# A change to a kernel

A Trainium2 kernel in raw Bass. Each change is traced through the code before it is run; then its result is given, and at the end why.

## The inputs

The reference program's inputs, by name, type and shape:

~~~text
x: float32 [2, 512, 1024]
ctx_4096: float32 [2, 1024, 1024]
L0_attn_attn_qkvw: float32 [1024, 3072]
L0_attn_attn_qkvb: float32 [3072]
L0_attn_attn_ow: float32 [1024, 1024]
L0_attn_attn_ob: float32 [1024]
L0_xattn_x1_scale: float32 [1]
L0_xattn_x1_zp: float32 [1]
L0_xattn_x2_scale: float32 [1]
L0_xattn_x2_zp: float32 [1]
L0_ffn_W_base: float32 [1024, 1024]
L0_ffn_b_base: float32 [1024]
L0_ffn_W_router: float32 [8, 1024]
L0_ffn_A: float32 [8, 16, 1024]
L0_ffn_B: float32 [8, 1024, 16]
~~~

## The kernel

This version passes the check below. Parts that the changes do not touch are left out, as marked.

~~~python
import concourse.bass as bass
from concourse import mybir
from concourse.alu_op_type import AluOpType as ALU
from contextlib import ExitStack
def decoder_layer(nc, xT, x, wqkv, qkvb, ow, ob, ctx_in, scales, wbT, bb, art, bt, out):
    f32, f32r, bf16, f16, u32 = mybir.dt.float32, mybir.dt.float32r, mybir.dt.bfloat16, mybir.dt.float16, mybir.dt.uint32
    ACT = mybir.ActivationFunctionType
    AX = mybir.AxisListType.X
    P = 128
    H = x.shape[1]
    TOK = x.shape[0]
    NB = ctx_in.shape[0]
    S = TOK // NB
    KT = H // P
    HD = 32
    HPG = P // HD
    G = H // P
    QT = S // P
    NS = HPG * QT
    UNITS = G * NB
    SM_SCALE = float(HD) ** -0.5
    NE = 8
    ER = art.shape[2] - NE
# ... lines 24 to 33 left out
    with es:
# ... lines 35 to 38 left out
        big_hi = at("big_hi", 0, [P, NB, KT, S], f32r)
        big_lo = at("big_lo", 32, [P, NB, KT, S], f32r)
        big_raw = at("big_raw", 32, [P, NB, KT, S], f32)
        warm = at("warm", 140, [P, S], bf16)
        w_hi = at("w_hi", 64, [P, 3, KT, P], f32r)
        w_lo = at("w_lo", 76, [P, 3, KT, P], f32r)
        w_raw = at("w_raw", 88, [P, 3, KT, P], f32)
        q_hi = at("q_hi", 100, [P, S], f32r)
        q_lo = at("q_lo", 102, [P, S], f32r)
        k_hi = at("k_hi", 104, [P, S], f32r)
        k_lo = at("k_lo", 106, [P, S], f32r)
        qp = at("qp", 108, [P, 2, HPG, S], f32r)
        kp = at("kp", 124, [P, 2, HPG, S], f32r)
        probs = at("probs", 140, [P, HPG, QT, S], f32)
        v_nat = at("v_nat", 172, [P, 2, QT, P], f32)
        vT = at("vT", 176, [P, S], f32)
        l_col = at("l_col", 178, [P, 2, NS], f32)
        r_row = at("r_row", 178.25, [NS, P], f32)
        r_all = at("r_all", 186, [P, S], f32)
        ctxs = at("ctxs", 188, [P, S], f32)
# ... lines 59 to 62 left out
        c_raw = at("c_raw", 192, [P, H], f32)
        ob_sb = at("ob_sb", 200, [P, H], f32)
        c_q = at("c_q", 204, [P, H], bf16)
# ... lines 66 to 70 left out
        c_sum = at("c_sum", 182, [P, NB, H], f16)
# ... lines 72 to 77 left out
        c2 = at("c2", 64, [P, NB, KT, H], bf16)
# ... lines 79 to 83 left out
        quant = at("quant", 140, [P, H], f32)
        qtmp = at("qtmp", 132, [P, 2, H], f32)
        xres = at("xres", 124, [P, 2, H], f32)
        x1s = [at(f"x1s{q}", off, [P, H], f32) for q, off in enumerate((176, 172, 148, 152))]
        wb_raw = [at(f"wb_raw{h}", off, [P, KT, S], f32) for h, off in enumerate((156, 32))]
        wb_lo = [at(f"wb_lo{h}", off, [P, KT, S], f32r) for h, off in enumerate((156, 32))]
        wb_hi = [at(f"wb_hi{h}", off, [P, KT, S], f32r) for h, off in enumerate((64, 16))]
        corr = at("corr", 180, [P, NB, H], f32)
        c1 = at("c1", 188, [P, H], bf16)
        c1_sum = at("c1_sum", 191.75, [P, 2], f32)
        x2T = at("x2T", 0, [P, KT, P], f32)
        x2T_hi = [at(f"x2T_hi{q}", 4 + 4 * q, [P, KT, P], f32r) for q in range(2)]
        x2T_lo = [at(f"x2T_lo{q}", off, [P, KT, P], f32r) for q, off in enumerate((12, 104))]
        art_sb = at("art_sb", 108, [P, KT, ER + NE], f32)
        bt_hi = at("bt_hi", 100, [P, H], f32r)
        bt_lo = at("bt_lo", 144, [P, H], f32r)
        hw = at("hw", 120.5, [P, ER], f32)
        hwT_hi = at("hwT_hi", 121, [P, P], f32r)
        hwT_lo = at("hwT_lo", 121.5, [P, P], f32r)
        r3 = at("r3", 124, [P, 2, H], f32)
        bt_raw = at("bt_raw", 144, [P, H], f32)
        xb = at("xb", 180, [P, 2, H], f32)
        x2s = at("x2s", 192, [P, 2, H], f32)
        bb_sb = at("bb_sb", 200, [P, H], f32)
        banks = [es.enter_context(nc.psum_tensor(f"bank{i}", [P, 512], f32)) for i in range(8)]
# ... lines 109 to 114 stand in the diff
            return MAX[1] if isinstance(u, int) and u == UNITS - 2 else CTX
        out_banks = ((1, 7), (0, 2), (3, 4), (1, 7), (0, 2), (1, 7), (0, 2), (1, 7))
        sum_banks = ((5, 6), (0, 2))
        product_banks, c1_bank = (5, 6), 3
        base_banks, x2_banks, hidden_bank, hw_bank = ((0, 2), (1, 7)), (5, 6), 4, 3
        first_x2_banks = (0, 2)
        ctx_d = nc.dram_tensor("ctx_scratch", [H, TOK], f32).ap()
        c2_d = nc.dram_tensor("c2_scratch", [NB * KT, P, H], bf16).ap()
        x2_d = nc.dram_tensor("x2_scratch", [TOK, H], f32).ap()
        r_d = nc.dram_tensor("r_scratch", [NS, P], f32).ap()
        r_heads = r_d.rearrange("(j t) q -> j (t q)", t=QT)
        ow_v = ow.rearrange("(k p) n -> p k n", p=P)
        wb_v = wbT.rearrange("(k p) n -> p k n", p=P)
        ctx_v = ctx_d.rearrange("(k p) t -> p k t", p=P)
# ... lines 129 to 141 stand in the diff
        wv_in = es.enter_context(nc.semaphore("wv_in"))
        by_parity = {n: [es.enter_context(nc.semaphore(f"{n}_{q}")) for q in range(2)]
                     for n in ("a_in", "xr_in", "x2_in", "x2_out", "o_out")}
        packed = [es.enter_context(nc.semaphore(f"packed{j}")) for j in range(HPG)]
        block = es.enter_context(nc.Block())
        def steps_of(eng, step):
            step(0, 0, 0)
            step(1, 1, 0)
            step(2, 0, 1)
            step(3, 1, 1)
            with eng.Fori(2, G - 1) as g:
                step(2 * g, 0, g)
                step(2 * g + 1, 1, g)
            for s in range(UNITS - 2, UNITS + 2):
                step(s, s % 2, s // 2)
        def stages(s):
            if not isinstance(s, int):
# ... lines 159 to 162 left out
        def score_slot(n, second):
            return 6 + (34 * n + 14) // 15 if second else 2 + (38 * n + 14) // 15
        def transposed_slot(n, third):
            return 8 + (39 * n + 14) // 15 if third else 2 + 3 * n
        def raw_home(n):
            return n if n < 2 else 2 + n % 2
        def max_bank(s, n):
            return MAX[1 - n % 2] if isinstance(s, int) and s == UNITS else MAX[n % 3]
        def wait_alone(eng, semaphore, value):
            eng.wait_ge(semaphore, value)
            eng.sem_inc(sem["passed"], 1)
        def bank(i, lo=0, hi=512):
            return banks[i][:, lo:hi]
        @block.sync
        def _(sp):
            def load_x(b, k):
                sp.dma_start(big_raw[:, b, k], xT[k * P:(k + 1) * P, b * S:(b + 1) * S]).then_inc(big_in[b][k], 16)
# ... lines 180 to 187 stand in the diff
                load_x(1, k)
            for n in range(4):
                sp.dma_start(sc[:, n:n + 1], scales[n].rearrange("(a n) -> a n", a=1).to_broadcast([P, 1])).then_inc(sem["const_in"], 16)
            def pack(s, par, j, which):
                rows = slice(j * HD, (j + 1) * HD)
                if which == "q":
                    parts = ((qp, 0, q_hi), (qp, PACK_HI2, q_lo), (qp, PACK_LO, q_hi))
                else:
                    parts = ((kp, 0, k_hi), (kp, PACK_HI2, k_hi), (kp, PACK_LO, k_lo))
                if not isinstance(s, int) or s >= 2:
                    sp.wait_ge(sem["st_mm"], NS * (s - 2) + QT * (j + 1))
                for dst, row, src in parts:
                    sp.dma_start(dst[row:row + HD, par, j, :].bitcast(f32), src[rows, :].bitcast(f32)).then_inc(packed[j], 16)
            def load_ow(h, projected):
                sp.wait_ge(sem["proj_done"], projected)
                for k in range(0, KT, KT // 2):
                    sp.dma_start(big_raw[:, h, k:k + KT // 2], ow_v[:, k:k + KT // 2, h * S:(h + 1) * S]).then_inc(big_in[h][k], 16)
            def load_c2(b):
                sp.wait_ge(sem["c2_out"], 16 * KT * (b + 1))
# ... lines 207 to 214 left out
            def store_context(u, q, gu):
                wait_alone(sp, sem["ctx_ok"], u + 1)
                sp.dma_start(ctx_d[bass.ds(gu * P, P), q * S:(q + 1) * S], ctxs[:, :]).then_inc(sem["ctx_out"], 16)
# ... lines 218 to 222 left out
            def spread_recip(u):
# ... lines 224 to 226 left out
                for j in range(HPG):
                    sp.dma_start(r_all[j * HD:(j + 1) * HD, :], r_heads[j:j + 1, :].to_broadcast([HD, S])).then_inc(sem["r_in"], 16)
# ... lines 229 to 233 left out
            def step(s, par, g):
                proj, maxima, finish = stages(s)
                if proj:
                    if not isinstance(s, int) or s >= 1:
                        wait_alone(sp, sem["ctxq_ok"], s)
                    sp.dma_start(c_raw[:, :], ctx_tiles[bass.ds(s, 1)].rearrange("a p n -> (a p) n")).then_inc(sem["ctxq_in"], 16)
                begin = isinstance(s, int) and s == 0
                def load_w():
# ... lines 242 to 244 left out
                    sp.dma_start(w_raw[:].rearrange("p a k c -> p (a k c)"), wq_v[bass.ds(g + 1, 1)].rearrange("a p n -> (a p) n")).then_inc(sem["w_in"], 16)
# ... lines 246 to 256 left out
                if isinstance(s, int) and s == UNITS - 1:
                    sp.wait_ge(sem["w_split"], 3 * G - 1 + FIRST)
                    sp.wait_ge(sem["ctx_out"], 16 * (UNITS - 3))
# ... lines 260 to 266 left out
                    wait_alone(sp, sem["lo_ok"], 2 * s + 2)
                    if not begin:
                        pack(s, par, 0, "k")
                        pack(s, par, 1, "k")
                    if 2 not in early:
                        pack(s, par, 2, "q")
                if maxima:
                    store_shift(s, par)
                if isinstance(s, int) and s >= UNITS - 2:
                    load_ow(s + 2 - UNITS, 3 * s + 3)
                if proj:
                    pack(s, par, 2, "k")
                    if 3 not in early:
                        pack(s, par, 3, "q")
                    pack(s, par, 3, "k")
                    if begin:
                        load_w()
                if proj:
# ... lines 285 to 291 stand in the diff
            step(3, 1, 1)
            with sp.Fori(2, G - 1) as g:
                step(2 * g, 0, g)
                step(2 * g + 1, 1, g)
            step(UNITS - 2, 0, G - 1)
            step(UNITS - 1, 1, G - 1)
            def load_residual(n):
                q = n % 2
                if n >= 2:
                    sp.wait_ge(sem["r1_ok"], n - 1)
                sp.dma_start(xres[:, q, :], x[n * P:(n + 1) * P, :]).then_inc(by_parity["xr_in"][q], 16)
            def store_x2(n):
                sp.wait_ge(sem["x2_ok"], n + 1)
                sp.dma_start(x2_d[n * P:(n + 1) * P, :], qtmp[:, n % 2, :]).then_inc(by_parity["x2_out"][n % 2], 16)
            def load_x2(n, par):
                if not isinstance(n, int) or n >= 2:
                    sp.wait_ge(sem["xb_ok"], n - 1)
                    wait_alone(sp, sem["xt_mm"], n - 1)
# ... lines 310 to 312 left out
            def store(n, par):
                wait_alone(sp, sem["o_ok"], n + 1)
# ... lines 315 to 332 left out
            sp.wait_ge(sem["ctx_out"], 16 * (UNITS - 1))
            load_tile(4)
            sp.wait_ge(sem["a_mm"], 2)
            load_c2(1)
            load_tile(5)
            load_residual(4)
            for k in range(KT):
                sp.dma_start(wb_raw[0][:, k], wbT[k * P:(k + 1) * P, 0:S]).then_inc(sem["wb_in"], 16)
            sp.dma_start(bt_raw[:, :], bt).then_inc(sem["bt_in"], 16)
            load_tile(6)
            load_residual(5)
            store_x2(0)
            load_tile(7)
            store_x2(1)
            load_x2(0, 0)
            load_residual(6)
            store_x2(2)
            load_x2(1, 1)
            load_residual(7)
            store_x2(3)
# ... lines 353 to 359 stand in the diff
            store_x2(4)
            store_x2(5)
            load_x2(2, 0)
            load_x2(3, 1)
            store(0, 0)
            store_x2(6)
            store(1, 1)
            store_x2(7)
            for q in range(2):
                sp.wait_ge(by_parity["x2_out"][q], 16 * NT // 2)
            with sp.Fori(2, NT // 2) as i:
                load_x2(2 * i, 0)
                store(2 * i - 2, 0)
                load_x2(2 * i + 1, 1)
                store(2 * i - 1, 1)
            store(NT - 2, 0)
            for done, cols in (("o_second", slice(LAST_ACT, H)), ("o_first", slice(0, LAST_ACT))):
                sp.wait_ge(sem[done], 1)
                sp.dma_start(out[(NB * S - P):NB * S, cols], r3[:, 1, cols]).then_inc(by_parity["o_out"][1], 16)
# ... lines 379 to 381 left out
        def _(pe):
# ... lines 383 to 388 left out
            def out_group(n, h, k):
# ... lines 390 to 409 left out
                if n == 0:
                    pe.wait_ge(sem["ow_lo"], h * KT + k + 1)
# ... lines 412 to 418 left out
            def step(s, par, g):
# ... lines 420 to 422 left out
                def transpose_v():
# ... lines 424 to 428 left out
                    if isinstance(s, int) and s == 1:
                        pe.wait_ge(sem["const_ok"], 1)
# ... lines 431 to 433 left out
                def project(n):
# ... lines 435 to 459 left out
                    mm = split_mm(dst, (w_hi[:, piece, k, :], w_lo[:, piece, k, :]),
# ... lines 461 to 488 left out
                def score_t(n):
                    j, t = n // QT, n % QT
                    if n == 0:
                        pe.wait_ge(sem["shift_in"], 32 * (s - 1))
                        if isinstance(s, int) and s == 2:
                            pe.wait_ge(sem["plus_ok"], 1)
# ... lines 495 to 544 left out
                if first:
                    pe.wait_ge(sem["warm_ok"], 1)
# ... lines 547 to 574 left out
            def column_sums(b):
                pe.wait_ge(sem["ctx_added"], UNITS // NB * (b + 1))
# ... lines 577 to 593 left out
            def context_product(m):
# ... lines 595 to 601 left out
                if m == NT - 1:
                    pe.wait_ge(sem["xt_ok"], 2)
                for h in range(2):
                    for k in range(KT):
                        mm = nc.tensor.matmul(bank(product_banks[h]), c1T[:, m % 2, k, :], c2[:, m // (NT // 2), k, h * 512:(h + 1) * 512],
                                              start=(k == 0), stop=(k == KT - 1))
                mm.then_inc(sem["b_mm"], 1)
            def transpose_x2(n, par, i):
                pe.wait_ge(by_parity["x2_in"][par], 16 * (i + 1))
                if isinstance(n, int) and n == 0:
                    pe.wait_ge(sem["r1_ok"], NT - 1)
                    into = first_x2_banks
                else:
                    pe.wait_ge(sem["xt_ok"], n)
                    into = x2_banks
                    if isinstance(n, int) and n <= 2:
                        pe.wait_ge(sem["t_ok"], NT - 2 + n)
                for k in range(KT):
                    mm = nc.tensor.transpose(bank(into[k // 4], (k % 4) * P, (k % 4 + 1) * P), x2s[:, par, k * P:(k + 1) * P], ident[:, :])
                mm.then_inc(sem["xt_mm"], 1)
# ... lines 622 to 628 stand in the diff
                    mm = nc.tensor.matmul(banks[hidden_bank][:, 0:ER + NE], x2T[:, k, :], art_sb[:, k, :], start=(k == 0), stop=(k == KT - 1))
                mm.then_inc(sem["h_mm"], 1)
            def base(n, par, h):
                if h == 0:
                    pe.wait_ge(sem["xtlo_ok"], n + 1)
                    if not isinstance(n, int) or n >= 2:
                        pe.wait_ge(sem["r3_ok"], n - 1)
                    elif n == 1:
                        pe.wait_ge(sem["r1_ok"], NT)
                for k in range(KT):
                    if isinstance(n, int) and n == 0:
                        pe.wait_ge(sem["wb_lo_odd" if k % 2 else "wb_lo_even"], h * KT // 2 + k // 2 + 1)
                    split_mm(bank(base_banks[par][h]), (x2T_hi[par][:, k, :], x2T_lo[par][:, k, :]),
                             (wb_hi[h][:, k], wb_lo[h][:, k]), k, -1)
            def last_quarters(n, par):
                for q in range(2):
                    dst = banks[x2_banks[q]][:, 0:256]
                    cols = slice(q * 256, (q + 1) * 256)
                    bt_cols = slice(512 + q * 256, 768 + q * 256)
                    for k in range(KT):
                        if q == 0 and k == 4:
                            experts(n, par, (0,))
                        split_mm(dst, (x2T_hi[par][:, k, :], x2T_lo[par][:, k, :]),
                                 (wb_hi[1][:, k, cols], wb_lo[1][:, k, cols]), k, -1)
# ... lines 653 to 663 left out
            def experts(n, par, halves=(0, 1)):
                pe.wait_ge(sem["hwtlo_ok"], n + 1)
                if isinstance(n, int) and n == 0:
                    pe.wait_ge(sem["bt_ok"], 1)
# ... lines 668 to 712 left out
            for h in range(2):
                out_project(7, h)
            transpose_c1(6)
            transpose_x2(0, 0, 0)
            context_product(5)
            hidden(0)
            context_product(6)
            last_step(0, 0, 0, True)
            last_step(1, 1, 0, True)
            with pe.Fori(1, NT // 2 - 1) as i:
                last_step(2 * i, 0, i, True)
                last_step(2 * i + 1, 1, i, True)
            last_step(NT - 2, 0, NT // 2 - 1, True)
            last_step(NT - 1, 1, NT // 2 - 1, False)
        @block.scalar
        def _(act):
            def split_x(b, ks):
# ... lines 730 to 735 stand in the diff
            act.wait_ge(wv_in, 16)
            for half in (slice(0, KT // 2), slice(KT // 2, KT)):
                nc.scalar.activation(w_hi[:, 2, half].rearrange("p k c -> p (k c)"), w_raw[:, 2, half].rearrange("p k c -> p (k c)"), ACT.Identity).then_inc(sem["wv_hi"], 1)
            def step(s, par, g):
                proj, maxima, finish = stages(s)
                prev = not isinstance(s, int) or s >= 1
                def exp_scores(i):
                    j, t = i // QT, i % QT
                    act.wait_ge(sem["st_mm"], NS * (s - 2) + i + 1)
                    if i == 0 and (not isinstance(s, int) or s >= 3):
                        act.wait_ge(sem["pv_mm"], s - 2)
                    nc.scalar.activation(probs[:, j, t, :], bank(ST0 + i % 2), ACT.Exp).then_inc(sem["exp_ok"], 1)
                def exp_sum(n):
                    act.wait_ge(sem["rowmax"], NS * (s - 1) + n + 1)
                    nc.scalar.activation(bank(max_bank(s, n)), bank(max_bank(s, n)), ACT.Exp, bias=m_col[:, n:n + 1],
                                         accum_out=l_col[:, 1 - par, n:n + 1]).then_inc(sem["sum_ok"], 1)
                done, turned, third = 0, 0, isinstance(s, int) and s == 2
# ... lines 753 to 769 left out
                if proj:
                    act.wait_ge(sem["proj_done"], 3 * s + 3)
                    if not prev:
                        act.wait_ge(sem["scale_q"], 1)
# ... lines 774 to 793 left out
            def normalise_x1(n):
                act.wait_ge(sem["nm1"], n + 1)
                nc.scalar.activation(x1s[n % 4][:, :], x1s[n % 4][:, :], ACT.Identity, scale=mv[:, 3 * (n % 2), 2:3], bias=mv[:, 3 * (n % 2), 3:4]).then_inc(sem["x1_ok"], 1)
# ... lines 797 to 801 left out
                nc.scalar.activation(quant[:, :], x1s[n % 4][:, :], ACT.Relu, scale=sc[:, 4:5], bias=sc[:, 1:2]).then_inc(sem["qp1"], 1)
            def centre_c1(n):
                act.wait_ge(sem["qp2"], n + 1)
                if n == 0:
                    act.wait_ge(sem["ctx_out"], 16 * (UNITS - 1))
# ... lines 807 to 811 left out
            def copy_c1T(m):
# ... lines 813 to 815 left out
                nc.scalar.activation(c1T[:, m % 2].rearrange("p k c -> p (k c)"), banks[c1_bank][:, :].bitcast(bf16), ACT.Copy).then_inc(sem["c1T_ok"], 1)
            def scale_product(m):
# ... lines 818 to 821 left out
                for h in range(2):
                    last = nc.scalar.activation(qtmp[:, m % 2, h * 512:(h + 1) * 512], bank(product_banks[h]), ACT.Identity,
                                                scale=sc[:, 5:6], bias=kcol[:, 1:2])
                last.then_inc(sem["t_ok"], 1)
            def normalise_x2(m):
                act.wait_ge(sem["nm2"], m + 1)
                nc.scalar.activation(qtmp[:, m % 2, :], x1s[m % 4][:, :], ACT.Identity, scale=mv[:, 1 + m % 2, 2:3], bias=mv[:, 1 + m % 2, 3:4]).then_inc(sem["x2_ok"], 1)
            def round_wb(h, k):
                act.wait_ge(sem["wb_in"], 16 * (KT + 2 * h))
# ... lines 831 to 834 left out
                nc.scalar.activation(wb_hi[h][:, k], wb_raw[h][:, k], ACT.Identity).then_inc(sem["wb_hi"], 1)
            def copy_x2T(n, into=x2_banks):
                act.wait_ge(sem["xt_mm"], n + 1)
                if not isinstance(n, int) or n >= 1:
                    act.wait_ge(sem["h_mm"], n)
                    act.wait_ge(sem["xtlo_ok"], n)
                for h in range(2):
                    mm = nc.scalar.activation(x2T[:, 4 * h:4 * h + 4, :].rearrange("p k c -> p (k c)"), bank(into[h]), ACT.Copy)
                mm.then_inc(sem["xt_ok"], 1)
            def exp_logits(n):
                act.wait_ge(sem["rv3"], n + 1)
                nc.scalar.activation(rt[:, 8:16], rt[:, 0:8], ACT.Exp, bias=rt[:, 16:17]).then_inc(sem["re_ok"], 1)
            def normalise_out(n, par):
                act.wait_ge(sem["nm3"], n + 1)
                nc.scalar.activation(r3[:, par, :], r3[:, par, :], ACT.Identity, scale=mv[:, 0, 2:3], bias=mv[:, 0, 3:4]).then_inc(sem["o_ok"], 1)
# ... lines 850 to 911 left out
            def last_step(n, par, more):
# ... lines 913 to 918 left out
                nc.scalar.activation(r3[:, par, 0:LAST_ACT], r3[:, par, 0:LAST_ACT], ACT.Identity, scale=mv[:, 0, 2:3], bias=mv[:, 0, 3:4]).then_inc(sem["o_first"], 1)
# ... lines 920 to 926 left out
        def _(pool):
            def split_w(g_next, piece, done):
                pool.wait_ge(sem["w_in"], 16 * g_next)
                wait_alone(pool, sem["proj_done"], done)
                if piece == 0:
                    nc.gpsimd.tensor_scalar(w_raw[:, 0], w_raw[:, 0], SM_SCALE, 0.0, ALU.mult, ALU.add).then_inc(sem["w_scaled"], 1)
                    wait_alone(pool, sem["w_scaled"], g_next)
                nc.gpsimd.tensor_scalar(w_hi[:, piece], w_raw[:, piece], 1.0, 0.0, ALU.mult, ALU.add).then_inc(sem["w_hi_ok"], 1)
                pool.wait_ge(sem["w_hi_ok"], 3 * g_next + piece + FIRST - 1)
                nc.gpsimd.tensor_tensor(w_lo[:, piece], w_raw[:, piece], w_hi[:, piece].bitcast(f32), ALU.subtract).then_inc(sem["w_split"], 1)
            def split_first_wk(k):
                pool.wait_ge(big_in[0][k], 32)
                nc.gpsimd.tensor_scalar(w_hi[:, 1, k], w_raw[:, 1, k], 1.0, 0.0, ALU.mult, ALU.add).then_inc(sem["w_hi_ok"], 1)
                pool.wait_ge(sem["w_hi_ok"], k + 1)
                nc.gpsimd.tensor_tensor(w_lo[:, 1, k], w_raw[:, 1, k], w_hi[:, 1, k].bitcast(f32), ALU.subtract).then_inc(sem["w_split"], 1)
            nc.gpsimd.memset(ident[:, :], 0.0).then_inc(sem["idb_ok"], 1)
            nc.gpsimd.memset(ones16[:, :], 1.0).then_inc(sem["idb_ok"], 1)
            nc.gpsimd.memset(columns[:, :], 0.0).then_inc(sem["idb_ok"], 1)
            nc.gpsimd.memset(consts[:, 0:1], -0.5).then_inc(sem["idb_ok"], 1)
            nc.gpsimd.iota(iota[:, :], [[1, NE]], channel_multiplier=0, allow_small_or_imprecise_dtypes=True).then_inc(sem["idb_ok"], 1)
            pool.wait_ge(sem["idb_ok"], 5)
            nc.gpsimd.affine_select(out=ident[:, :], in_=ident[:, :], compare_op=ALU.not_equal, fill=1.0,
                                    base=0, pattern=[[-1, P]], channel_multiplier=1).then_inc(sem["idb_ok"], 1)
            pool.wait_ge(sem["idb_ok"], 6)
            nc.gpsimd.tensor_copy(identb[:, :], ident[:, :]).then_inc(sem["const_ok"], 1)
            for k in range(KT):
                split_first_wk(k)
            pool.wait_ge(sem["wv_hi"], 2)
            nc.gpsimd.tensor_tensor(w_lo[:, 2, KT // 2:KT], w_raw[:, 2, KT // 2:KT], w_hi[:, 2, KT // 2:KT].bitcast(f32), ALU.subtract).then_inc(sem["w_split"], 1)
            pool.wait_ge(sem["w_split"], FIRST + 2)
            nc.gpsimd.memset(kp[SHIFT:SHIFT + 2, :, :, :].bitcast(f32), 1.0).then_inc(sem["plus_ok"], 1)
            pool.wait_ge(sem["plus_ok"], 1)
            nc.gpsimd.memset(c_sum[:, :, :], 0.0).then_inc(sem["plus_ok"], 1)
            pool.wait_ge(sem["plus_ok"], 2)
            def add_context(s, b):
                wait_alone(pool, sem["ctxq_ok"], s + 1)
                if not isinstance(s, int) or s >= 1:
                    wait_alone(pool, sem["ctx_added"], s)
                nc.gpsimd.tensor_tensor(c_sum[:, b], c_sum[:, b], c_q[:, :], ALU.add).then_inc(sem["ctx_added"], 1)
            def split_ow(h, k):
                pool.wait_ge(big_in[h][k // 4 * 4], 48 - 16 * h)
                nc.gpsimd.tensor_scalar(big_hi[:, h, k], big_raw[:, h, k], 1.0, 0.0, ALU.mult, ALU.add).then_inc(sem["ow_hi"], 1)
                pool.wait_ge(sem["ow_hi"], h * KT + k + 1)
                nc.gpsimd.tensor_tensor(big_lo[:, h, k], big_raw[:, h, k], big_hi[:, h, k].bitcast(f32), ALU.subtract).then_inc(sem["ow_lo"], 1)
            def step(s, par, g, b):
                proj, maxima, finish = stages(s)
                split = proj and par == 1 and (not isinstance(s, int) or s < UNITS - 1)
# ... lines 974 to 976 left out
                if proj:
# ... lines 978 to 980 left out
                    wait_alone(pool, sem["ctxq_in"], 16 * (s + 1))
                    if isinstance(s, int) and s == 0:
                        pool.wait_ge(sem["sc_ok"], 3)
                    nc.gpsimd.tensor_scalar(c_raw[:, :], c_raw[:, :], sc[:, 6:7], sc[:, 3:4], ALU.mult, ALU.add).then_inc(sem["ctxq_1"], 1)
                if split:
# ... lines 986 to 991 left out
                if proj and (second or not split) and not (isinstance(s, int) and s == UNITS - 1):
                    add_context(s, b)
            def split_tile(n):
                home, q, ks = n if n < 2 else 2 + n % 2, n % 2, slice(0, KT - 1)
                pool.wait_ge(by_parity["a_in"][q], 16 * (n // 2 + 1))
                if n == 0:
                    pool.wait_ge(sem["ctxq_ok"], UNITS)
# ... lines 999 to 1004 left out
                nc.gpsimd.tensor_scalar(cx_hi[home][:, ks], cx_raw[raw_home(n)][:, ks], 1.0, 0.0, ALU.mult, ALU.add).then_inc(sem["cx_pool"], 1)
                pool.wait_ge(sem["cx_pool"], n + 1)
                nc.gpsimd.tensor_tensor(cx_lo[home][:, ks], cx_raw[raw_home(n)][:, ks], cx_hi[home][:, ks].bitcast(f32), ALU.subtract).then_inc(sem["cx_lo_ok"], 1)
            step(0, 0, 0, 0)
            step(1, 1, 0, 0)
            step(2, 0, 1, 0)
            step(3, 1, 1, 0)
            for b in range(NB):
                with pool.Fori(2 + b * (G // NB - 2), G // NB + b * (G // NB - 1)) as g:
                    step(2 * g, 0, g, b)
                    step(2 * g + 1, 1, g, b)
            step(UNITS - 2, 0, G - 1, 1)
            step(UNITS - 1, 1, G - 1, 1)
            for k in range(KT // 2, KT):
                split_ow(0, k)
            add_context(UNITS - 1, 1)
            split_tile(0)
            split_tile(1)
            for k in range(KT):
                split_ow(1, k)
# ... lines 1025 to 1031 stand in the diff
                pool.wait_ge(sem[ve], n)
                nc.gpsimd.tensor_tensor(mv[:, row, 2:3], mv[:, row, 1:2], consts[:, 0:1], ALU.pow).then_inc(sem[ok], 1)
            def add_correction(m):
                pool.wait_ge(sem["corr_ok"], m // (NT // 2) + 1)
                pool.wait_ge(sem["qp1"], m + 1)
                nc.gpsimd.tensor_tensor(x1s[m % 4][:, :], x1s[m % 4][:, :], corr[:, m // (NT // 2), :], ALU.add).then_inc(sem["x1c_ok"], 1)
            def split_wb(h, k):
                pool.wait_ge(sem["wb_hi"], h * KT + k + 1)
                nc.gpsimd.tensor_tensor(wb_lo[h][:, k], wb_raw[h][:, k], wb_hi[h][:, k].bitcast(f32), ALU.subtract).then_inc(sem["wb_lo_odd"], 1)
            def add_bias(n, par, i):
                pool.wait_ge(by_parity["x2_in"][par], 16 * (i + 1))
                if not isinstance(n, int) or n >= 2:
                    pool.wait_ge(sem["r3_ok"], n - 1)
                elif n == 1:
                    pool.wait_ge(sem["x1c_ok"], NT)
                nc.gpsimd.tensor_tensor(xb[:, par, :], x2s[:, par, :], bb_sb[:, :], ALU.add).then_inc(sem["xb_ok"], 1)
            def rstd1(n):
                rstd("ve1", "rstd1", n + 1, 3 * (n % 2))
# ... lines 1050 to 1087 left out
            pool.wait_ge(sem["bt_in"], 32)
            add_bias(0, 0, 0)
            rstd2(5)
            add_correction(7)
            add_bias(1, 1, 0)
            rstd("ve3", "rstd3", 1, 0)
            rstd2(6)
            rstd("ve3", "rstd3", 2, 0)
            rstd2(7)
            with pool.Fori(1, NT // 2 - 1) as i:
                add_bias(2 * i, 0, i)
                rstd("ve3", "rstd3", 2 * i + 1, 0)
                add_bias(2 * i + 1, 1, i)
                rstd("ve3", "rstd3", 2 * i + 2, 0)
            add_bias(NT - 2, 0, NT // 2 - 1)
            pool.wait_ge(sem["hwtlo_ok"], NT - 1)
            add_bias(NT - 1, 1, NT // 2 - 1)
            rstd("ve3", "rstd3", NT - 1, 0)
            rstd("ve3", "rstd3", NT, 0)
        @block.vector
# ... lines 1108 to 1124 stand in the diff
            dve.wait_ge(sem["scale_q"], 1)
            def quant_constants():
                dve.wait_ge(sem["const_in"], 16 * 4)
                nc.vector.reciprocal(sc[:, 4:5], sc[:, 0:1])
                nc.vector.reciprocal(sc[:, 6:7], sc[:, 2:3])
                nc.vector.tensor_scalar(sc[:, 5:6], sc[:, 0:1], sc[:, 2:3], None, ALU.mult)
                nc.vector.tensor_scalar(sc[:, 7:8], sc[:, 1:2], 0.0, QMAX, ALU.max, ALU.min)
                nc.vector.tensor_scalar(sc[:, 8:9], sc[:, 3:4], 0.0, QMAX, ALU.max, ALU.min).then_inc(sem["sc_ok"], 1)
                dve.wait_ge(sem["sc_ok"], 1)
                nc.vector.tensor_scalar(sc[:, 7:9], sc[:, 7:9], MAGIC, -MAGIC, ALU.add, ALU.add).then_inc(sem["sc_ok"], 1)
                dve.wait_ge(sem["sc_ok"], 2)
                nc.vector.tensor_tensor(sc[:, 9:10], sc[:, 7:8], sc[:, 1:2], ALU.subtract)
                nc.vector.tensor_tensor(sc[:, 10:11], sc[:, 8:9], sc[:, 3:4], ALU.subtract).then_inc(sem["sc_ok"], 1)
                dve.wait_ge(sem["sc_ok"], 3)
                for n in range(2):
                    last = nc.vector.tensor_scalar(consts[:, 1 + n:2 + n], sc[:, 7 + n:8 + n], MAGIC, None, ALU.add)
                last.then_inc(sem["sc_ok"], 1)
                dve.wait_ge(sem["sc_ok"], 4)
            def divide(u):
                dve.wait_ge(sem["r_in"], 16 * HPG * (u + 1))
                dve.wait_ge(sem["pv_mm"], u + 1)
                if isinstance(u, int) and u >= UNITS - 1:
                    dve.wait_ge(sem["ctx_out"], 16 * (u - 1))
                elif not isinstance(u, int) or u >= 1:
                    dve.wait_ge(sem["ctx_out"], 16 * u)
                nc.vector.tensor_tensor(ctxs[:, :], bank(context_bank(u)), r_all[:, :], ALU.mult).then_inc(sem["ctx_ok"], 1)
# ... lines 1151 to 1165 left out
            def step(s, par, g):
# ... lines 1167 to 1180 left out
                def clip_context(s):
                    dve.wait_ge(sem["ctxq_1"], s + 1)
                    if not isinstance(s, int) or s >= 1:
                        dve.wait_ge(sem["c2_out"], 16 * s)
                    nc.vector.tensor_scalar(c_raw[:, :], c_raw[:, :], 0.0, QMAX, ALU.max, ALU.min).then_inc(sem["ctxq_2"], 1)
                def round_context(s):
                    dve.wait_ge(sem["ctxq_2"], s + 1)
                    if not isinstance(s, int) or s >= 1:
                        dve.wait_ge(sem["ctx_added"], s)
                    nc.vector.tensor_scalar(c_q[:, :], c_raw[:, :], MAGIC, consts[:, 2:3], ALU.add, ALU.subtract).then_inc(sem["ctxq_ok"], 1)
# ... lines 1191 to 1247 left out
            def column_correction(b):
                dve.wait_ge(sem["cs_mm"], b + 1)
                for h in range(2):
                    last = nc.vector.tensor_scalar(corr[:, b, h * 512:(h + 1) * 512], bank(sum_banks[b][h]), sc[:, 9:10], sc[:, 5:6], ALU.mult, ALU.mult)
# ... lines 1252 to 1266 left out
            nc.vector.tensor_scalar(sc[:, 11:12], sc[:, 9:10], sc[:, 10:11], float(H), ALU.mult, ALU.mult).then_inc(sem["sc_ok"], 1)
            nc.vector.tensor_scalar(consts[:, 3:4], consts[:, 1:2], -1.0, None, ALU.mult).then_inc(sem["sc_ok"], 1)
# ... lines 1269 to 1282 left out
            def minus_mean(row, n, ok, done):
                dve.wait_ge(sem[ok], n)
                nc.vector.tensor_scalar(mv[:, row, 3:4], mv[:, row, 0:1], mv[:, row, 2:3], -1.0, ALU.mult, ALU.mult).then_inc(sem[done], 1)
# ... lines 1286 to 1301 left out
            def row_correction(m):
# ... lines 1303 to 1305 left out
                nc.vector.tensor_scalar(kcol[:, 0:1], c1_sum[:, m % 2:m % 2 + 1], sc[:, 10:11], sc[:, 11:12], ALU.mult, ALU.add).then_inc(sem["k1"], 1)
                dve.wait_ge(sem["k1"], m + 1)
                nc.vector.tensor_scalar(kcol[:, 1:2], kcol[:, 0:1], sc[:, 5:6], None, ALU.mult).then_inc(sem["kc_ok"], 1)
# ... lines 1309 to 1317 left out
            def split_wb(h, k):
                dve.wait_ge(sem["wb_hi"], h * KT + k + 1)
                nc.vector.tensor_tensor(wb_lo[h][:, k], wb_raw[h][:, k], wb_hi[h][:, k].bitcast(f32), ALU.subtract).then_inc(sem["wb_lo_even"], 1)
            def split_x2T(n, par):
                dve.wait_ge(sem["xt_ok"], n + 1)
                if not isinstance(n, int) or n >= 2:
                    dve.wait_ge(sem["c_mm"], n - 1)
                nc.vector.tensor_copy(x2T_hi[par][:].rearrange("p k c -> p (k c)"), x2T[:].rearrange("p k c -> p (k c)")).then_inc(sem["xthi_ok"], 1)
                dve.wait_ge(sem["xthi_ok"], n + 1)
                nc.vector.tensor_tensor(x2T_lo[par][:, :, :], x2T[:, :, :], x2T_hi[par][:, :, :].bitcast(f32), ALU.subtract).then_inc(sem["xtlo_ok"], 1)
            def route(n):
                logits = banks[hidden_bank][:, ER:ER + NE]
                wait_alone(dve, sem["h_mm"], n + 1)
                nc.vector.max(rt[:, 0:8], logits).then_inc(sem["rv1"], 1)
                wait_alone(dve, sem["rv1"], n + 1)
                nc.vector.max_index(ridx[:, :], rt[:, 0:8], logits).then_inc(sem["rv2"], 1)
                nc.vector.tensor_scalar(rt[:, 16:17], rt[:, 0:1], -1.0, None, ALU.mult).then_inc(sem["rv3"], 1)
                dve.wait_ge(sem["rv2"], n + 1)
                nc.vector.tensor_copy(rt[:, 21:23], ridx[:, 0:2]).then_inc(sem["rw1"], 1)
                dve.wait_ge(sem["re_ok"], n + 1)
# ... lines 1338 to 1341 left out
                nc.vector.tensor_scalar(rt[:, 19:21], rt[:, 8:10], rt[:, 18:19], SCALING, ALU.mult, ALU.mult).then_inc(sem["weights"], 1)
                dve.wait_ge(sem["weights"], 4 * n + 3)
                dve.wait_ge(sem["rw1"], n + 1)
                for e in range(2):
                    last = nc.vector.tensor_scalar(rt[:, 24 + 8 * e:32 + 8 * e], iota[:, :], rt[:, 21 + e:22 + e], rt[:, 19 + e:20 + e],
                                                   ALU.is_equal, ALU.mult)
# ... lines 1348 to 1353 left out
                nc.vector.tensor_tensor(hw[:, :].rearrange("p (e r) -> p e r", r=R), banks[hidden_bank][:, 0:ER].rearrange("p (e r) -> p e r", r=R),
                                        rt[:, 24:32].unsqueeze(2).to_broadcast([P, NE, R]), ALU.mult).then_inc(sem["hw_ok"], 1)
# ... lines 1356 to 1406 left out
            dve.wait_ge(sem["bt_in"], 16)
            dve.wait_ge(sem["cx_split"], NT // 2)
            nc.vector.tensor_copy(bt_hi[:, :], bt_raw[:, :]).then_inc(sem["bt_hi_ok"], 1)
            dve.wait_ge(sem["bt_hi_ok"], 1)
            nc.vector.tensor_tensor(bt_lo[:, :], bt_raw[:, :], bt_hi[:, :].bitcast(f32), ALU.subtract).then_inc(sem["bt_ok"], 1)
# ... lines 1412 to 1444 left out
            def output_stats(n, par, i):
# ... lines 1446 to 1454 left out
                if not isinstance(n, int) or n >= 1:
                    dve.wait_ge(sem["o_ok"], n)
# ... lines 1457 to 1459 left out
            def last_step(n, par, i, more):
# ... lines 1461 to 1469 left out
                dve.wait_ge(sem["o_ok"], n)
                parts = st[:].rearrange("p q a b -> p (q a) b")
                for part, (lo, hi) in enumerate(((0, 512), (512, 768), (768, 1024))):
# ... lines 1473 to 1477 left out
                    nc.vector.tensor_tensor(r3[:, par, lo:hi], source, xb[:, par, lo:hi], ALU.add).then_inc(sem["r3_half"], 1)
                    dve.wait_ge(sem["r3_half"], part + 1)
# ... lines 1480 to 1487 left out
                nc.vector.tensor_scalar(r3[:, par, LAST_ACT:H], r3[:, par, LAST_ACT:H], mv[:, 0, 2:3], mv[:, 0, 3:4], ALU.mult, ALU.add).then_inc(sem["o_second"], 1)
# ... lines 1489 to 1511 left out
def kernel(x, ctx_4096, L0_attn_attn_qkvw, L0_attn_attn_qkvb, L0_attn_attn_ow, L0_attn_attn_ob,
# ... lines 1513 to 1517 left out
    P = 128
    B, S, H = x.shape
    G = H // P
    c = np.ascontiguousarray
    x2d = np.asarray(x).reshape(B * S, H)
    arrays = {
        "xT": c(x2d.T),
# ... lines 1525 to 1528 left out
        "ob": c(L0_attn_attn_ob),
# ... lines 1530 to 1535 left out
    ar = np.concatenate([np.asarray(L0_ffn_A).reshape(E * R, H), np.asarray(L0_ffn_W_router)], axis=0)
    arrays["art"] = c(ar.T.reshape(G, P, E * R + E).transpose(1, 0, 2))
    arrays["bt"] = c(np.asarray(L0_ffn_B).transpose(0, 2, 1).reshape(E * R, H))
    nc = bacc.Bacc("TRN2", target_bir_lowering=False, num_devices=1)
    aps = [nc.dram_tensor(f"in_{n}", a.shape, mybir.dt.from_np(a.dtype), kind="ExternalInput").ap() for n, a in arrays.items()]
    out = nc.dram_tensor("out", (B * S, H), mybir.dt.float32, kind="ExternalOutput").ap()
    decoder_layer(nc, *aps, out)
    r = run_bass_kernel_spmd(nc, [{f"in_{n}": a for n, a in arrays.items()}], core_ids=[0])
    return r.results[0]["out"].reshape(B, S, H)
~~~

## The check

Each version is built for the chip and then run in the instruction-level simulator with its race detector on. The run must end, and the outputs must be finite and agree with the reference within bounds. A version can fail by a data race, a semaphore race, a deadlock, NaN or inf, wrong values, a read of memory that it has not written, or a refusal by the build. The simulator fills memory that was never written with NaN and refuses most reads of bytes that still belong to an earlier tile.

## Change 1, to the kernel above

~~~diff
--- before.py
+++ after.py
@@ -109,6 +109,7 @@
         PROJ0, PROJ1, ST0, CTX = 0, 1, 4, 6
         MAX = (2, 3, 7)
         LAST_ACT = 384
+        BY_ACT = (1, 2)
         def rows_bank(s):
             return CTX if isinstance(s, int) and s == UNITS else PROJ0
         def context_bank(u):
@@ -129,13 +130,13 @@
         ctx_tiles = ctx_in.rearrange("b (k p) n -> (b k) p n", p=P)
         names = """x_hi_ok x_lo_ok wq_hi wq_lo bias_in const_in w_in w_hi_ok w_split proj_done hi_ok lo_ok vT_ok vt_mm v_ok
         max_mm rowmax m_mm m_hi_ok m_ok shift_in st_mm exp_ok sum_ok pv_mm r_ok r_mm r_row_ok r_out r_in ctx_ok
-        ctx_out const_ok idb_ok ctxq_in ctxq_1 ctxq_2 ctxq_ok c2_out ow_hi ow_lo wb_in const_w
+        ctx_out const_ok idb_ok ctxq_in ctxq_1 ctxq_2 ctxq_ok c2_out ow_hi ow_lo wb_in
         cs_mm corr_ok sc_ok
         cx_pool cx_hi_ok cx_lo_ok cx_split cx7_hi cx7_lo xr_ok a_half a_mm r1_half r1_ok st1 mv1 ve1 rstd1 nm1 x1_ok qp1 qp2 c1_ok tr_mm c1T_ok
         b_mm k1 kc_ok x1c_ok t_ok r2_ok st2 mv2 ve2 rstd2 nm2 x2_ok
-        bt_in bt_hi_ok bt_ok art_in wb_hi wb_lo_even wb_lo_odd xt_mm xt_ok xthi_ok xtlo_ok h_mm rv1 rv2 rv3 re_ok
+        bt_in bt_hi_ok bt_ok late_in wb_hi wb_lo_even wb_lo_odd xt_mm xt_ok xthi_ok xtlo_ok h_mm rv1 rv2 rv3 re_ok
         rw1 weights comb_ok hw_ok hwt_mm hwthi_ok hwtlo_ok c_mm c_half xb_ok r3_ok st3 mv3 ve3 rstd3 nm3
-        wv_hi o_ok o_first o_second r3_half passed plus_ok ctx_added scale_q w_scaled warm_ok""".split()
+        wv_hi o_ok o_first o_second r3_half passed plus_ok ctx_added scale_q w_scaled warm_ok wq_act""".split()
         sem = {n: es.enter_context(nc.semaphore(n)) for n in names}
         big_in = [[es.enter_context(nc.semaphore(f"big_in{b}_{k}")) for k in range(KT)] for b in range(NB)]
         c2_in = [es.enter_context(nc.semaphore(f"c2_in{b}")) for b in range(NB)]
@@ -180,8 +181,9 @@
             wq_v = wqkv.rearrange("g p a k c -> g p (a k c)")
             for k in range(KT):
                 sp.dma_start(w_raw[:, 0:2, k], wqkv[0, :, 0:2, k]).then_inc(big_in[0][k], 16)
-                load_x(0, k)
-                if k == 0:
+                if k not in BY_ACT:
+                    load_x(0, k)
+                if k == 2:
                     sp.dma_start(bias[:, :, :], qkvb).then_inc(sem["bias_in"], 16)
             sp.dma_start(w_raw[:, 2], wqkv[0, :, 2]).then_inc(wv_in, 16)
             for k in range(KT):
@@ -285,7 +287,7 @@
                     wait_alone(sp, sem["ctxq_ok"], s + 1)
                     sp.dma_start(c2_d[bass.ds(s, 1)].rearrange("a p n -> (a p) n"), c_q[:, :]).then_inc(sem["c2_out"], 16)
                 if isinstance(s, int) and s == 1:
-                    sp.dma_start(ob_sb[:, :], ob.rearrange("(a n) -> a n", a=1).to_broadcast([P, H])).then_inc(sem["const_w"], 16)
+                    sp.dma_start(ob_sb[:, :], ob.rearrange("(a n) -> a n", a=1).to_broadcast([P, H])).then_inc(sem["late_in"], 16)
             step(0, 0, 0)
             step(1, 1, 0)
             step(2, 0, 1)
@@ -353,7 +355,7 @@
             sp.wait_ge(sem["xr_ok"], NT)
             sp.dma_start(bb_sb[:, :], bb.rearrange("(a n) -> a n", a=1).to_broadcast([P, H])).then_inc(sem["bt_in"], 16)
             sp.wait_ge(sem["a_mm"], NT - 1)
-            sp.dma_start(art_sb[:, :, :], art).then_inc(sem["art_in"], 16)
+            sp.dma_start(art_sb[:, :, :], art).then_inc(sem["late_in"], 16)
             sp.wait_ge(sem["a_half"], NT)
             for k in range(0, KT, KT // 2):
                 sp.dma_start(wb_raw[1][:, k:k + KT // 2], wb_v[:, k:k + KT // 2, S:2 * S]).then_inc(sem["wb_in"], 16)
@@ -622,7 +624,7 @@
             def hidden(n):
                 pe.wait_ge(sem["xt_ok"], n + 1)
                 if isinstance(n, int) and n == 0:
-                    pe.wait_ge(sem["art_in"], 16)
+                    pe.wait_ge(sem["late_in"], 32)
                 else:
                     pe.wait_ge(sem["hw_ok"], n)
                 for k in range(KT):
@@ -730,6 +732,10 @@
                 for k in ks:
                     act.wait_ge(big_in[b][k], 32 - 16 * b)
                     nc.scalar.activation(big_hi[:, b, k], big_raw[:, b, k], ACT.Identity).then_inc(sem["x_hi_ok"], 1)
+                    if b == 0 and k >= 2:
+                        nc.scalar.activation(w_hi[:, 0, k], w_raw[:, 0, k], ACT.Copy, scale=SM_SCALE).then_inc(sem["wq_act"], 1)
+            for k in BY_ACT:
+                act.dma_start(big_raw[:, 0, k], xT[k * P:(k + 1) * P, 0:S]).then_inc(big_in[0][k], 16)
             split_x(0, range(KT))
             act.wait_ge(sem["bias_in"], 16)
             nc.scalar.activation(bias[:, :, 0], bias[:, :, 0], ACT.Copy, scale=SM_SCALE).then_inc(sem["scale_q"], 1)
@@ -1025,7 +1031,7 @@
             split_tile(2)
             def residual(n):
                 if n == 0:
-                    pool.wait_ge(sem["const_w"], 16)
+                    pool.wait_ge(sem["late_in"], 16)
                 pool.wait_ge(by_parity["xr_in"][n % 2], 16 * (n // 2 + 1))
                 nc.gpsimd.tensor_tensor(xres[:, n % 2, :], xres[:, n % 2, :], ob_sb[:, :], ALU.add).then_inc(sem["xr_ok"], 1)
             def rstd(ve, ok, n, row):
@@ -1108,17 +1114,22 @@
         def _(dve):
             nc.vector.memset(warm[:, :], 1.0).then_inc(sem["warm_ok"], 1)
             def split_wq(k):
-                dve.wait_ge(big_in[0][k], 32)
-                nc.vector.tensor_scalar(w_hi[:, 0, k], w_raw[:, 0, k], SM_SCALE, None, ALU.mult).then_inc(sem["wq_hi"], 1)
-                dve.wait_ge(sem["wq_hi"], k + 1)
+                if k < 2:
+                    dve.wait_ge(big_in[0][k], 32)
+                    nc.vector.tensor_scalar(w_hi[:, 0, k], w_raw[:, 0, k], SM_SCALE, None, ALU.mult).then_inc(sem["wq_hi"], 1)
+                    dve.wait_ge(sem["wq_hi"], k + 1)
+                else:
+                    dve.wait_ge(sem["wq_act"], k - 1)
                 nc.vector.scalar_tensor_tensor(w_lo[:, 0, k], w_raw[:, 0, k], SM_SCALE, w_hi[:, 0, k].bitcast(f32),
                                                ALU.mult, ALU.subtract).then_inc(sem["wq_lo"], 1)
             def split_x(b, ks):
                 for k in ks:
-                    if b == 0:
+                    if b == 0 and k < 2:
                         split_wq(k)
                     dve.wait_ge(sem["x_hi_ok"], b * KT + k + 1)
                     nc.vector.tensor_tensor(big_lo[:, b, k], big_raw[:, b, k], big_hi[:, b, k].bitcast(f32), ALU.subtract).then_inc(sem["x_lo_ok"], 1)
+                    if b == 0 and k >= 2:
+                        split_wq(k)
             split_x(0, range(KT))
             dve.wait_ge(sem["wv_hi"], 1)
             nc.vector.tensor_tensor(w_lo[:, 2, 0:KT // 2], w_raw[:, 2, 0:KT // 2], w_hi[:, 2, 0:KT // 2].bitcast(f32), ALU.subtract).then_inc(sem["wq_lo"], 1)
~~~

### Trace

1. The diff, hunk by hunk.
- `BY_ACT = (1, 2)`: new constant, x slices 1 and 2.
- Names: `const_w` and `art_in` go; `late_in` and `wq_act` arrive.
- SP prologue: `load_x(0, 1)` and `load_x(0, 2)` leave SP, and the bias DMA moves from k=0 to k=2. Touches `big_raw`, `big_in[0][k]`, `bias_in`.
- SP: the `ob_sb` load increments `late_in`.
- SP: the `art_sb` load increments `late_in`.
- PE `hidden(0)`: waits `late_in` 32.
- ACT: issues the two x DMAs first; `split_x` writes `w_hi[:, 0, k]` for k=2..7 and increments `wq_act`.
- Pool `residual(0)`: waits `late_in` 16.
- DVE: `split_wq(k)` has two branches, and for k≥2 it runs after the x_lo subtraction.

2. Name and scope. `BY_ACT` is assigned beside `LAST_ACT`, before the engine blocks, so both the SP and ACT closures see it. The printed users of the old semaphores are one increment and one wait for each of `const_w` and `art_in`, all four renamed. Left-out lines using the old names cannot be seen.

3. Do all x slices still arrive once? With KT = 8, SP issues w_raw for k=0..7 and x for k=0,3,4,5,6,7. ACT issues k=1 and 2 from `xT[k * P:(k + 1) * P, 0:S]`, the same source as `load_x(0, k)` with b=0. The destination `big_raw[:, 0, k]` is 512×4 = 2 KiB per partition, and for k=1 it begins at 34 KiB. The printed buffers live at that time (`w_raw` at 88, `warm` at 140, `w_hi` at 64) do not cover it. The ACT queue is HWDGE, and the transfer is f32 to f32, so no cast is asked for.

4. Can the two issuers of `big_in[0][1]` confuse a wait? SP's w_raw DMA gives 16 and ACT's x DMA gives 16. Completion order is open, since issue order does not order DMAs. The printed readers are ACT `32 - 16 * b` = 32, Pool 32 in `split_first_wk`, and DVE 32 for k<2. Each needs the full sum of both transfers, so neither partial arrival passes. The Trainium skill's "DMA: Bandwidth & Descriptors" warns about two in-flight DMAs sharing a semaphore when a wait asks for less than everything in flight; here 32 is everything.
A third increment comes only through `load_ow`, on k=0 and k=4, after `wait_ge(sem["proj_done"], projected)`. Slices 1 and 2 never get one. Slice 0 still counts 16+16+16 = 48, both first loads being on SP, and `split_ow(0, k)` waits 48. For h=1 the value is 16+16 = 32, unchanged.

5. Bias move. The reader is `act.wait_ge(sem["bias_in"], 16)` after `split_x(0, range(KT))`. SP issues this DMA without a wait in the printed prologue, so ACT receives it whatever its place. DVE then passes `scale_q` 1.

6. `late_in`: can Pool's wait for 16 be met by the art load? The first increment is ob at s==1. The art DMA stands behind `sp.wait_ge(sem["xr_ok"], NT)`. Each `xr_ok` comes from `residual(n)`, and `residual(0)` has the wait for 16 ahead of it. So with NT=8, eight residuals must finish before SP can issue art: the art increment is ordered after Pool's wait. At that wait only ob can have contributed, and 16 means ob landed in full.
PE needs 32: ob's 16 plus art's 16. Partial art completions leave 17..31. The value 32 is reachable because SP goes on past `a_mm` NT-1; `hidden(0)` follows `out_project(7, h)`, so PE has supplied the a_mm count before it blocks. That closes both the mix-up and the cycle.

7. ACT's new operation. Inputs are `w_raw[:, 0, k]`, P×128 f32 in SBUF; output is `w_hi[:, 0, k]`, f32r in SBUF; `ACT.Copy` with a float scale is the form already used on bias. Values: fma(x, SM_SCALE, 0), rounded to f32r on output, where DVE previously multiplied and rounded. DVE then forms `w_raw*SM_SCALE - w_hi`, so a differing rounding of w_hi is carried by w_lo. The sum stays w·scale to split accuracy. No wrong-value path appears.
Is w_raw filled? ACT has just waited `big_in[0][k]` 32, which covers the w_raw[:, 0:2, k] DMA.

8. DVE handshake. k=0: `big_in` 32, wq_hi→1, waits 1, w_lo, wq_lo→1, then x_hi_ok 1, x_lo. k=1: the same, wq_hi→2. k=2: x_hi_ok 3, x_lo, then `wq_act` ≥ k-1 = 1. ACT's first `wq_act` is k=2, so 1 means w_hi[2] is written. k=4: needs 3, from ACT slices 2,3,4. k=7: needs 6, and ACT gives six in total. Increments are attached to the activations, all from one in-order engine, so no count stands for the wrong slice.
DVE no longer waits `big_in[0][k]` for k≥2, yet it reads w_raw. ACT waited 32 before producing `wq_act`, and DVE waits on that; x_hi_ok carries the same order for big_raw. Ordering is transitive.

9. Cycle? ACT in `split_x(0, ...)` waits only on big_in, and its own DMAs are issued before that. DVE waits on ACT. Nothing in the ACT loop waits on DVE. Pool `split_first_wk` writes piece 1 only, disjoint from ACT's piece 0.

10. Removed effect: `wq_hi` now ends at 2, not 8. The only printed wait is DVE's own k+1 for k<2, reaching 2. Lines 435 to 459 of PE are left out; a wait there for more would hang, but none is visible.

11. Does w_lo reach PE safely? For k≥2 w_lo is now written after x_lo, where it used to come before. A PE wait on x_lo_ok alone would no longer cover w_lo; a wait on wq_lo would. The deciding lines are among 435 to 459. The printed part shows a dedicated `wq_lo` increment on each slice, with no DVE reader of it. It ends at 8 after the loop, then 9 with the wv half, as before. Waiting it also covers ACT's w_hi, since DVE waited `wq_act` first. This remains unseen, not closed.

12. Reuse of w_raw and w_hi for g=1. The guard of `load_w` is partly left out. ACT's read of w_raw[:, 0, k] precedes `wq_act`, then DVE's w_lo and `wq_lo`, so a guard resting on DVE's last split also covers ACT's read. Pool's rewrite of w_hi waits `proj_done`, which follows PE's uses.

13. Weighing. All printed counts balance. The riskiest new access is DVE's read of `w_hi[:, 0, k]` written by ACT, closed by `dve.wait_ge(sem["wq_act"], k - 1)`. The merged `late_in` is held by the `xr_ok` NT wait. The remaining risk is PE's unseen first-projection waits after the x_lo/w_lo swap. The forecast is that the version passes.

Verdict before the run: it passes the check (chance of passing: 86 in 100).

### Result

The version passed the check. It also gave the right result on a Trainium2 chip.

## Why change 1 passed

A near version failed with a semaphore race:

~~~text
SemaphoreRace: Activation (I-3729) increments semaphore 102:wq_hi from 2 to 3 and is not ordered after DVE (I-5251)'s wait for it >= 1, which can be met by DVE (I-5249) (incremented it to 1) and also by this update: on hardware the wait may pass after either.
~~~

From that version to this one (the hunks that bear on the fault; 4 others are left out):

~~~diff
--- before.py
+++ after.py
@@ -131,11 +131,11 @@
         names = """x_hi_ok x_lo_ok wq_hi wq_lo bias_in const_in w_in w_hi_ok w_split proj_done hi_ok lo_ok vT_ok vt_mm v_ok
         max_mm rowmax m_mm m_hi_ok m_ok shift_in st_mm exp_ok sum_ok pv_mm r_ok r_mm r_row_ok r_out r_in ctx_ok
-        ctx_out const_ok idb_ok ctxq_in ctxq_1 ctxq_2 ctxq_ok c2_out ow_hi ow_lo wb_in const_w
+        ctx_out const_ok idb_ok ctxq_in ctxq_1 ctxq_2 ctxq_ok c2_out ow_hi ow_lo wb_in
         cs_mm corr_ok sc_ok
         cx_pool cx_hi_ok cx_lo_ok cx_split cx7_hi cx7_lo xr_ok a_half a_mm r1_half r1_ok st1 mv1 ve1 rstd1 nm1 x1_ok qp1 qp2 c1_ok tr_mm c1T_ok
         b_mm k1 kc_ok x1c_ok t_ok r2_ok st2 mv2 ve2 rstd2 nm2 x2_ok
-        bt_in bt_hi_ok bt_ok art_in wb_hi wb_lo_even wb_lo_odd xt_mm xt_ok xthi_ok xtlo_ok h_mm rv1 rv2 rv3 re_ok
+        bt_in bt_hi_ok bt_ok late_in wb_hi wb_lo_even wb_lo_odd xt_mm xt_ok xthi_ok xtlo_ok h_mm rv1 rv2 rv3 re_ok
         rw1 weights comb_ok hw_ok hwt_mm hwthi_ok hwtlo_ok c_mm c_half xb_ok r3_ok st3 mv3 ve3 rstd3 nm3
-        wv_hi o_ok o_first o_second r3_half passed plus_ok ctx_added scale_q w_scaled warm_ok""".split()
+        wv_hi o_ok o_first o_second r3_half passed plus_ok ctx_added scale_q w_scaled warm_ok wq_act""".split()
         sem = {n: es.enter_context(nc.semaphore(n)) for n in names}
         big_in = [[es.enter_context(nc.semaphore(f"big_in{b}_{k}")) for k in range(KT)] for b in range(NB)]
@@ -734,5 +734,5 @@
                     nc.scalar.activation(big_hi[:, b, k], big_raw[:, b, k], ACT.Identity).then_inc(sem["x_hi_ok"], 1)
                     if b == 0 and k >= 2:
-                        nc.scalar.activation(w_hi[:, 0, k], w_raw[:, 0, k], ACT.Copy, scale=SM_SCALE).then_inc(sem["wq_hi"], 1)
+                        nc.scalar.activation(w_hi[:, 0, k], w_raw[:, 0, k], ACT.Copy, scale=SM_SCALE).then_inc(sem["wq_act"], 1)
             for k in BY_ACT:
                 act.dma_start(big_raw[:, 0, k], xT[k * P:(k + 1) * P, 0:S]).then_inc(big_in[0][k], 16)
@@ -1120,5 +1120,5 @@
                     dve.wait_ge(sem["wq_hi"], k + 1)
                 else:
-                    dve.wait_ge(sem["wq_hi"], k + 1)
+                    dve.wait_ge(sem["wq_act"], k - 1)
                 nc.vector.scalar_tensor_tensor(w_lo[:, 0, k], w_raw[:, 0, k], SM_SCALE, w_hi[:, 0, k].bitcast(f32),
                                                ALU.mult, ALU.subtract).then_inc(sem["wq_lo"], 1)
~~~

The change splits the writing of `w_hi[:, 0, k]` between two engines: DVE for k<2, ACT for k≥2. The ACT loop waits only on `big_in[b][k]`, so nothing holds it behind DVE. The place most easily broken is therefore the count DVE waits on before it reads `w_hi`.

This version gives each producer its own semaphore. Only DVE increments `wq_hi`, to 1 and 2, and waits `k + 1`. Only ACT increments `wq_act`, six times for k=2 to 7, and DVE waits `k - 1`, that is 1 to 6. ACT is in order, so each count names one slice.

The near version had ACT's k≥2 activation do `.then_inc(sem["wq_hi"], 1)`. The message names ACT's update from 2 to 3 and DVE's wait for `wq_hi` >= 1, its first wait. ACT's update is ordered neither after that wait nor after DVE's own k=0 write, so it could meet the wait in place of that write. DVE could then read `w_hi[:, 0, 0]` too early (on a chip, not run). The deciding rule follows from the message: a wait meant for one write must not be one that another engine's increment can meet when that increment is ordered neither after the write nor after the wait. ACT's later `wq_act` increments also run ahead of DVE's waits, but each comes after ACT's earlier ones, so none can stand in for them.

The merged `late_in` holds too: art is issued after `sp.wait_ge(sem["xr_ok"], NT)`, and `residual(0)` waits 16 before its first `xr_ok`.

The trace in hindsight. Step 8 decided it: it recounted `wq_act` as 1 for k=2 and 6 for k=7, with a single in-order producer. Step 10 has `wq_hi` ending at 2 with DVE's own waits only; together they show what the near version lacked, though no step asked what a shared `wq_hi` would do. Step 6 closes the merge: 16 can only be ob, and 32 is both loads. Steps 10, 11 and 12 left doubts on left-out lines: PE's waits on `wq_hi` or `wq_lo`, and the guard in `load_w`. The simulator pass settles these for the checker, with no hang and no race reported. The chip result was also right, which shows only that run.

To carry over. When part of a producer's work moves to another engine, check whether both engines increment one semaphore: if a wait meant for one engine's write can be met by the other's unordered increment, the count no longer names a slice. When two loads share a semaphore and a wait asks for less than the sum of both, look for the wait chain that issues the second only after the first has landed in full or its reader has passed.
